# Graph layer: normalised nodes, edge MLP, sums per destination, residual added

A Trainium2 kernel in raw Bass, and a series of changes to it. Each change is traced through the code, then its result is given.

Vector and ScalarE normalise the node rows chunk by chunk: `stats` and `write_h` centre, scale and rectify a chunk in `x_sb`, with ScalarE supplying the square roots through `root`. TensorE turns the normalised rows into two node tables in DRAM, and ScalarE also keeps packed words of them in `h_tab`. A gather loop of `PERIOD` steps per cycle then fetches table rows by indirect DMA into four slots of `gath`, adds the window and edge terms, rectifies, sums per destination window and adds the result into `out_sb`. Groups of four tiles also pass through PSUM bank 6 (`ps_p`): early rows gathered straight from `x_rows`, and the tail of each cycle but the last, looked up in `h_tab`. All order between engines comes from explicit semaphores, where each wait names a count that increments attached to finished instructions or DMAs must reach.

## The inputs

The reference program's inputs, by name, type and shape:

~~~text
x: float32 [12500, 48]
src: int32 [400000]
dst: int32 [400000]
edge_attr_32: float32 [400000, 32]
L0_gnn_W1: float32 [128, 128]
L0_gnn_b1: float32 [128]
L0_gnn_W2: float32 [128, 48]
L0_gnn_b2: float32 [48]
~~~

## The kernel

This version passes the check below. Parts that the changes do not touch are left out, as marked.

~~~python
from contextlib import ExitStack
import concourse.bass as bass
from concourse import mybir
F32 = mybir.dt.float32
I32 = mybir.dt.int32
F32R = mybir.dt.float32r
ALU = mybir.AluOpType
ACT = mybir.ActivationFunctionType
AX = mybir.AxisListType
ds = bass.ds
P = 128
BANK = 512
TILES = 4
SLOTS = 4
WIN = 48
EPS = 1e-5
PAD_NODE = 64
PERIOD = 8
BLOCKS = 9
RUN_PARTS = (6, 5)
PARTS = sum(RUN_PARTS)
LOW_BITS = 12
SPLIT_BITS = 6
WORD_SHIFT = 12
FIELD_SHIFT = 24
FIELD_MARK = 1 << FIELD_SHIFT + SPLIT_BITS - 1
HT_SLOTS = 4
EARLY = 16
EARLY_A = 32
EARLY_B = 8
EARLY_C = 24
LEAD = 4
STEP_TILES = (4, 3)
TWO_STEPS = sum(STEP_TILES)
LEAD_TILES = LEAD // 2 * TWO_STEPS
GATHER_TILES = PERIOD // 2 * TWO_STEPS
CYCLE_TILES = GATHER_TILES + TILES
CYCLES = 95
EXTRA = 4
EXTRA_TILES = EXTRA // 2 * TWO_STEPS
PAD_TILES = 3
COUNT_PIECES = 16
ALL_TILES = EARLY * TILES + LEAD_TILES + CYCLES * CYCLE_TILES - TILES + EXTRA_TILES
def gnn(nc, x_rows, x_main, x_last, x_t, src_t, src_p, dst_t, dst_n, edge_t, w1, b1, w2, b2, out_t):
    feat, n_nodes = x_t.shape
    edge_feat, edge_cols = edge_t.shape
    hidden = w1.shape[1]
# ... lines 48 to 83 left out
    a_table = nc.dram_tensor("a_table", [padded, hidden], F32).ap()
    b_table = nc.dram_tensor("b_table", [padded, hidden], F32).ap()
    dst_row = nc.dram_tensor("dst_row", [P, n_tiles], F32).ap()
    key_row = nc.dram_tensor("key_row", [P, p_cols], F32).ap()
    base_row = nc.dram_tensor("base_row", [1, groups], F32).ap()
    ctx = ExitStack()
    with ctx:
        def sb(name, shape, dt=F32):
            return ctx.enter_context(nc.sbuf_tensor(name, shape, dt))
        def sem(name):
            return ctx.enter_context(nc.semaphore(name))
# ... lines 95 to 105 left out
        sums = sb("sums", [P, 2 * WIN])
        sums_p = sb("sums_p", [P, WIN])
        idx = sb("idx", [P, SLOTS, TILES], I32)
        work = sb("work", [P, node_tiles * feat])
        h_tab = sb("h_tab", [P, BLOCKS * PARTS, words], F32R)
        early_c = sb("early_c", [P, EARLY_C, feat])
        early_stat = sb("early_stat", [P, 5, early_tiles])
        p_hot_sb = sb("p_hot", [P, 2 * chunk_tiles * 2 * feat], F32R)
        early_now = sb("early_now", [P, TILES, feat])
        p_h = sb("p_h", [P, TILES, feat])
        rhs_p = sb("rhs_p", [P, hidden])
        p_b2_deg = sb("p_b2_deg", [P, feat])
        p_deg = sb("p_deg", [P, 1])
        key_sb = sb("key_sb", [P, 3, p_cols])
        key_iota = sb("key_iota", [P, BLOCKS])
        part_from = sb("part_from", [P, PARTS + 1])
        sq_sb = sb("sq_sb", [P, 16, feat])
        stat = sb("stat", [P, 5, chunk_tiles])
        ident_r = sb("ident_r", [P, P], F32R)
        h_t = sb("h_t", [h_rows, HT_SLOTS, 2 * P], F32R)
        w_raw = sb("w_raw", [h_rows, 2, hidden])
        w_ab = sb("w_ab", [h_rows, 2, 2, hidden], F32R)
        w2_sb = sb("w2_sb", [hidden, feat])
        b2_bc = sb("b2_bc", [P, feat])
# ... lines 130 to 143 left out
        gen_off = sb("gen_off", [P, gen_k])
        gen_msg = sb("gen_msg", [P, feat])
        out_sb = nodes[0:feat, 0:n_nodes]
        half_stage = chunk_tiles * 2 * hidden
        ab_stage = nodes[:, 0:2 * half_stage].rearrange("p (b j t h) -> p b j t h", b=2, j=chunk_tiles, t=2)
        win_at = 2 * half_stage
        dst_bc = nodes[e_row:e_row + WIN, win_at:win_at + SLOTS * e_cols].rearrange("p (s c) -> p s c", s=SLOTS)
        first_node = nodes[e_row:e_row + WIN, win_at + SLOTS * e_cols:win_at + SLOTS * e_cols + groups]
        bc_at = win_at + SLOTS * e_cols + groups
        base_bc = nodes[:, bc_at:bc_at + groups]
        early_at = bc_at + groups
        early_a = nodes[:, early_at:early_at + EARLY_A * feat].rearrange("p (t f) -> p t f", f=feat)
        gath_cols = gath[:].rearrange("p s t h -> p (s t h)")
        early_b = gath_cols[:, SLOTS * e_cols - EARLY_B * feat:SLOTS * e_cols].rearrange("p (t f) -> p t f", f=feat)
        assert EARLY_B * feat <= e_cols
# ... lines 159 to 163 left out
        early_h = dst_sb[:, 0:early_tiles * feat].bitcast(F32).rearrange("p (t f) -> p t f", f=feat)
        early_parts = ((early_b, 0, EARLY_B), (early_a[:, 0:16, :], EARLY_B, 16), (early_a[:, 16:32, :], EARLY_B + 16, 16),
                       (early_c[:, 0:12, :], EARLY_B + EARLY_A, 12), (early_c[:, 12:24, :], EARLY_B + EARLY_A + 12, 12))
        held = EARLY_B + EARLY_A + 12
        p_dst_bc = nodes[e_row:e_row + WIN, 0:e_cols]
        dst_nat = dst_rel[:]
        gen_oh = h_tab[:].rearrange("p q f -> p (q f)")[:, 0:gen_k * gen_cols].rearrange("p (k c) -> p k c", k=gen_k)
        x_sb = work[:].rearrange("p (j f) -> p j f", f=feat)
        x_sb_i = x_sb.bitcast(I32)
        at = 0
        def part(cols):
            nonlocal at
            at += cols
            assert at <= node_tiles * feat
            return work[:, at - cols:at]
# ... lines 179 to 197 left out
        ps = ctx.enter_context(nc.psum_tensor("ps", [P, 8, BANK], F32))
# ... lines 199 to 202 left out
        ps_out = ps[0:feat, 3, 0:2 * WIN]
        ps_sum_p = ps[:, 2, 2 * WIN:3 * WIN]
        ps_out_p = ps[0:feat, 3, 2 * WIN:3 * WIN]
        ps_cov = ps[0:1, 4, 0:1]
        ps_run = ps[:, 4:6, 0:RUN_PARTS[0] * words]
        ps_p = ps[:, 6, :]
        iota_ps = ps[:, 7, 0:WIN]
        key_iota_ps = ps[:, 7, WIN:WIN + BLOCKS]
        stores = ((0, 3), (3, 7))
        store_of = [k for k, (u0, u1) in enumerate(stores) for _ in range(u0, u1)]
        x_first, x_second, x_rest = sem("x_first"), sem("x_second"), sem("x_rest")
        x_tail, xt_in, pads_zero = sem("x_tail"), sem("xt_in"), sem("pads_zero")
        w_in, we_in, w2_in = sem("w_in"), sem("we_in"), sem("w2_in")
        dst_in, dst_nat_in, src_in = sem("dst_in"), sem("dst_nat_in"), sem("src_in")
        dst_float, dst_row_stored = sem("dst_float"), sem("dst_row_stored")
# ... lines 218 to 260 left out
        def group_of(k, it):
            if k < LEAD:
                return EARLY + k
            k -= LEAD
            c = min(k // PERIOD, cycles - 1)
            return EARLY + LEAD + c * (PERIOD + 1) + k - c * PERIOD + it * (PERIOD + 1)
        def step_tiles(k):
            return STEP_TILES[k % 2]
        def within(k):
            return k // 2 * TWO_STEPS + k % 2 * STEP_TILES[0]
        def tile_of(k, it):
            if k < LEAD:
                return early_tiles + within(k)
            k -= LEAD
            c = min(k // PERIOD, cycles - 1)
            return early_tiles + LEAD_TILES + c * CYCLE_TILES + within(k - c * PERIOD) + it * CYCLE_TILES
        def p_tile(c, it):
            return early_tiles + LEAD_TILES + GATHER_TILES + (c + it) * CYCLE_TILES
        kinds = 8
        def by_kind(rows):
            a, b = early_tiles, early_tiles + LEAD_TILES
            c = b + (cycles - 1) * CYCLE_TILES
            first, n = STEP_TILES[0], CYCLE_TILES
            early = rows[:, 0:a].rearrange("p (g t) -> p g t", t=TILES)
            lead = rows[:, a:b].rearrange("p (j t) -> p j t", t=TWO_STEPS)
            whole = rows[:, b:c].rearrange("p (c t) -> p c t", t=n)
            steps = whole[:, :, 0:GATHER_TILES].rearrange("p c (j t) -> p c j t", t=TWO_STEPS)
            last = rows[:, c:c + GATHER_TILES + EXTRA_TILES].rearrange("p (j t) -> p j t", t=TWO_STEPS)
            return (early, lead[:, :, 0:first], lead[:, :, first:], steps[:, :, :, 0:first], steps[:, :, :, first:],
                    whole[:, :, GATHER_TILES:], last[:, :, 0:first], last[:, :, first:])
        def bases_by_kind(row):
            a, b = EARLY, EARLY + LEAD
            c = b + (cycles - 1) * (PERIOD + 1)
            lead = row[:, a:b].rearrange("p (j h) -> p j h", h=2)
            whole = row[:, b:c].rearrange("p (c g) -> p c g", g=PERIOD + 1)
            steps = whole[:, :, 0:PERIOD].rearrange("p c (j h) -> p c j h", h=2)
            last = row[:, c:groups].rearrange("p (j h) -> p j h", h=2)
            return (row[:, 0:a], lead[:, :, 0], lead[:, :, 1], steps[:, :, :, 0], steps[:, :, :, 1], whole[:, :, PERIOD],
                    last[:, :, 0], last[:, :, 1])
        def fills(k, it):
            return k // SLOTS + 1 + PERIOD // SLOTS * it
        def p_group(c, it):
            return EARLY + LEAD + PERIOD + (c + it) * (PERIOD + 1)
        def place_p(c, it):
            return 2 * c + 1 + 2 * it if c < EARLY else c + EARLY + it
        def place_e(c, it):
            return 2 * c + 2 * it
        block = ctx.enter_context(nc.Block())
        @block.sync
        def _(sp):
            sp.dma_start(x_sb[:, 0:chunk_tiles, :], x_main[:, 0:chunk_tiles, :]).then_inc(x_first, 16)
            sp.dma_start(x_sb[:, chunk_tiles:2 * chunk_tiles, :], x_main[:, chunk_tiles:2 * chunk_tiles, :]
                         ).then_inc(x_second, 16)
            sp.dma_start(x_sb[:, 2 * chunk_tiles:full, :], x_main[:, 2 * chunk_tiles:full, :]).then_inc(x_rest, 16)
            sp.wait_ge(pads_zero, 1)
            for r in (0, feat):
# ... lines 317 to 319 left out
            sp.wait_ge(tail_zero, 1)
            sp.dma_start(x_sb[0:last, full, :], x_last).then_inc(x_tail, 16)
            sp.dma_start(dst_sb[:], dst_t).then_inc(dst_in, 16)
            sp.dma_start(dst_nat.bitcast(I32), dst_n).then_inc(dst_nat_in, 16)
            sp.dma_start(src_sb[:, early_tiles:n_tiles], src_t[:, early_tiles:n_tiles]).then_inc(src_in, 16)
            sp.dma_start(key_sb[:, 0, :].bitcast(I32), src_p).then_inc(src_in, 16)
            for s in range(SLOTS):
                sp.dma_start(rhs[e_row:k_rows, s, :], w1[2 * feat:2 * feat + edge_feat, :]).then_inc(we_in, 16)
            sp.dma_start(rhs_p[0:feat, :], w1[feat:2 * feat, :]).then_inc(we_in, 16)
            sp.dma_start(rhs_p[feat:e_row, :], w1[2 * feat:2 * feat + edge_feat // 2, :]).then_inc(we_in, 16)
            sp.dma_start(rhs_p[e_row + WIN:P, :], w1[2 * feat + edge_feat // 2:2 * feat + edge_feat, :]).then_inc(we_in, 16)
            sp.dma_start(w2_sb[:], w2).then_inc(w2_in, 16)
            sp.dma_start(b2_bc[:], b2.partition_broadcast(P)).then_inc(w2_in, 16)
            def load_edges(k, it, first):
                s, u = it * PERIOD + k, k % SLOTS
                if not first:
                    sp.wait_ge(z_ready, s - SLOTS + 1)
                cols = step_tiles(k) * P
                sp.dma_start(dst_bc[:, u, 0:cols], dst_flat[:, ds(tile_of(k, it) * P, cols)].partition_broadcast(WIN)
                             ).then_inc(dst_loaded[u], 16)
                sp.dma_start(lhs[e_row:k_rows, u, 0:cols], edge_t[:, ds(tile_of(k, it) * P, cols)]).then_inc(loaded[u], 16)
            def load_key(c, it, first=False):
                n = c + it
                if not first:
                    sp.wait_ge(p_hot_ready, TILES * n)
                sp.dma_start(p_key, key_flat[:, ds(n * e_cols, e_cols)].partition_broadcast(P)).then_inc(p_key_in, 16)
            for c in range(chunks):
                if c == 2:
                    sp.wait_ge(base_ready, 1)
                    sp.dma_start(base_row, base_f[:]).then_inc(base_stored, 16)
                if c == 3:
                    sp.wait_ge(base_stored, 16)
                    sp.dma_start(base_bc, base_row.partition_broadcast(P)).then_inc(base_spread, 16)
                    sp.wait_ge(dst_float, 1)
                    sp.dma_start(dst_row, dst_nat).then_inc(dst_row_stored, 16)
# ... lines 355 to 361 left out
                if c == 5:
                    sp.dma_start(out_sb[:, win_at:bc_at], x_t[:, win_at:bc_at]).then_inc(xt_in, 16)
                    sp.wait_ge(key_step, 4)
                    sp.dma_start(key_row, key_sb[:, 2, :]).then_inc(key_stored, 16)
# ... lines 366 to 369 left out
                if c == 6:
                    sp.wait_ge(key_stored, 16)
                    sp.wait_ge(words_kept, 1)
                    load_key(0, 0, True)
            def load_a(k, it):
                g, u = group_of(k, it), k % SLOTS
                base = sp.value_load(base_i[0:1, ds(g, 1)], min_val=0, max_val=n_nodes - WIN)
                sp.dma_start(rhs[0:WIN, u, :], a_table[ds(base, WIN), :]).then_inc(loaded[u], 16)
            def store_front(k):
                part = slice(k * front_piece, (k + 1) * front_piece)
# ... lines 380 to 388 left out
            def load_tail(g, tile, place, first=False):
                if not first:
                    sp.wait_ge(p_z_ready, place)
                sp.dma_start(p_dst_bc, dst_flat[:, ds(tile * P, e_cols)].partition_broadcast(WIN)).then_inc(p_dst_in, 16)
                sp.dma_start(p_lhs[feat:e_row, :], edge_t[0:edge_feat // 2, ds(tile * P, e_cols)]).then_inc(p_loaded, 16)
                sp.dma_start(p_lhs[e_row + WIN:P, :], edge_t[edge_feat // 2:edge_feat, ds(tile * P, e_cols)]
# ... lines 395 to 437 left out
                def load_tile(t):
                    sp.dma_start(gen_idx[:, 0:1], src_t[:, ds(t, 1)], allow_slow_non_contiguous=True).then_inc(g_idx_in, 16)
                    sp.dma_start(gen_idx[:, 1:2], dst_t[:, ds(t, 1)], allow_slow_non_contiguous=True).then_inc(g_idx_in, 16)
                    sp.dma_start(lhs[e_row:k_rows, 1, 0:P], edge_t[:, ds(t * P, P)]).then_inc(g_e_in, 16)
# ... lines 442 to 460 left out
        def _(pool):
            nc.gpsimd.memset(x_sb[:, full, :], 0.0).then_inc(tail_zero, 1)
            nc.gpsimd.memset(ident[:], 0.0).then_inc(ident_zero, 1)
            pool.wait_ge(ident_zero, 1)
            nc.gpsimd.affine_select(out=ident[:], in_=ident[:], compare_op=ALU.not_equal, fill=1.0, base=0,
                                    pattern=[[-1, P]], channel_multiplier=1).then_inc(ident_ready, 1)
            nc.gpsimd.memset(ones_col[:], 1.0).then_inc(ones_ready, 1)
            nc.gpsimd.iota(iota_gen[:, 0:WIN], [[1, WIN]], base=0, channel_multiplier=0,
                           allow_small_or_imprecise_dtypes=True).then_inc(iota_ready, 1)
            nc.gpsimd.iota(iota_part[:], [[0, 1]], base=0, channel_multiplier=1,
                           allow_small_or_imprecise_dtypes=True).then_inc(iota_ready, 1)
            nc.gpsimd.iota(key_iota[:], [[P, BLOCKS]], base=0, channel_multiplier=1,
                           allow_small_or_imprecise_dtypes=True).then_inc(iota_ready, 1)
            nc.gpsimd.iota(part_from[:], [[span, PARTS + 1]], base=0, channel_multiplier=0,
                           allow_small_or_imprecise_dtypes=True).then_inc(iota_ready, 1)
            pool.wait_ge(early_in, 16)
            for q, (rows, first, count) in enumerate(early_parts):
                for t in range(count):
                    pool.indirect_dma_start(rows[:, t, :], None, x_rows, bass.IndirectOffsetOnAxis(
                        ap=src_sb[:, first + t:first + t + 1], axis=0)).then_inc(early_rows[q], 16)
            for k in range(len(stores)):
                pool.wait_ge(b_stored[k][0], 16 * ((chunks + 1) // 2))
                pool.wait_ge(b_stored[k][1], 16 * (chunks // 2))
            def gather_group(k, it):
                s, u = it * PERIOD + k, k % SLOTS
                pool.wait_ge(idx_ready, s + 1)
                pool.sem_inc(waited)
                for t in range(step_tiles(k)):
                    pool.indirect_dma_start(
                        gath[:, u, t, :], None, b_table,
                        bass.IndirectOffsetOnAxis(ap=idx[:, u, t:t + 1], axis=0)).then_inc(gathered[u], 16)
            for k in range(LEAD):
                if k == SLOTS - 1:
                    pool.wait_ge(early_ready, 1)
                gather_group(k, 0)
            with pool.Fori(0, cycles) as it:
                for k in range(LEAD, LEAD + PERIOD):
                    gather_group(k, it)
            for k in range(fetched - EXTRA, fetched):
                gather_group(k, 0)
            nc.gpsimd.iota(iota_gen[:, WIN:gen_cols], [[1, gen_cols - WIN]], base=WIN, channel_multiplier=0,
                           allow_small_or_imprecise_dtypes=True).then_inc(iota_ready, 1)
            nc.gpsimd.iota(gen_off[:], [[gen_cols, gen_k]], base=0, channel_multiplier=0,
                           allow_small_or_imprecise_dtypes=True).then_inc(iota_ready, 1)
            pool.wait_ge(flag_ready, 1)
            outside = pool.value_load(flag[0:1, 0:1], min_val=0, max_val=n_edges)
            with pool.If(outside > 0):
                pool.wait_ge(summed, fetched)
                with pool.Fori(0, true_tiles) as t:
                    pool.wait_ge(g_idx_in, 32 * (t + 1))
                    pool.sem_inc(waited)
                    pool.indirect_dma_start(gen_b, None, b_table, bass.IndirectOffsetOnAxis(
                        ap=gen_idx[:, 0:1], axis=0)).then_inc(g_gathered, 16)
                    pool.indirect_dma_start(gen_a, None, a_table, bass.IndirectOffsetOnAxis(
                        ap=gen_idx[:, 1:2], axis=0)).then_inc(g_gathered, 16)
            with pool.Else():
                pool.nop()
        @block.scalar
        def _(act):
            def root(c):
                act.wait_ge(var_ready, c + 1)
                nc.scalar.activation(stat[:, 3, :], stat[:, 2, :], ACT.Sqrt).then_inc(std_ready, 1)
            def keep_hi(c):
                act.wait_ge(h_ready, c + 1)
                if c >= 2:
                    act.wait_ge(h_turned, (c - 1) * units)
                nc.scalar.copy(h_pair[:, c % 2, :, 0:feat], x_sb[:, c * chunk_tiles:(c + 1) * chunk_tiles, :]).then_inc(hi_ready, 1)
            def keep_words(c):
                part = slice(c * chunk_tiles, (c + 1) * chunk_tiles)
                act.wait_ge(packed, c + 1)
                nc.scalar.copy(h_tab[:, part, 0:feat], x_sb[:, part, :])
                nc.scalar.copy(h_tab[:, part, feat:words], pack_low[c % 2].rearrange("p (j w) -> p j w", w=whole)
                               ).then_inc(words_kept, 1)
            def take_ht(n):
                act.wait_ge(h_turned, n + 1)
                if n >= HT_SLOTS:
                    act.wait_ge(prod_ready, n - HT_SLOTS + 1)
                nc.scalar.copy(h_t[0:2 * feat, n % HT_SLOTS, :], ps_ht[:, n % 2, :]).then_inc(ht_ready, 1)
            def take_ab(c, u):
                act.wait_ge(prod_ready, c * units + u + 1)
# ... lines 541 to 543 left out
                nc.scalar.copy(ab_stage[:, c % 2, 2 * u:2 * u + 2, :, :].rearrange("p j t h -> p j (t h)"),
                               ps_ab[:, (c * units + u) % 4, :, :]).then_inc(ab_ready, 1)
            act.dma_start(src_sb[:, 0:early_tiles], src_t[:, 0:early_tiles]).then_inc(early_in, 16)
            act.wait_ge(ident_ready, 1)
            nc.scalar.copy(ident_r[:], ident[:]).then_inc(ident_copied, 1)
            root(0)
            act.wait_ge(w_in, 80)
            nc.scalar.copy(w_ab[:, 0, :, :], w_raw[:]).then_inc(w_hi_ready, 1)
            keep_hi(0)
            take_ht(0)
# ... lines 554 to 569 left out
            act.wait_ge(iota_ready, 4)
            nc.scalar.copy(iota_ps, iota_gen[:, 0:WIN]).then_inc(iota_copied, 1)
            nc.scalar.copy(key_iota_ps, key_iota[:]).then_inc(iota_copied, 1)
            act.wait_ge(w2_in, 32)
            for k in range(len(stores)):
# ... lines 575 to 577 left out
                act.wait_ge(a_stored[k][1], 16 * (chunks // 2))
            act.wait_ge(rel_ready, kinds)
            act.wait_ge(first_ready, 1)
            def take_idx(k, it):
                s, u, n = it * PERIOD + k, k % SLOTS, step_tiles(k)
                act.wait_ge(summed, s - SLOTS + 1)
                nc.scalar.copy(idx[:, u, 0:n], src_sb[:, ds(tile_of(k, it), n)]).then_inc(idx_ready, 1)
            def weigh_b2(k, it):
                s, u = it * PERIOD + k, k % SLOTS
# ... lines 587 to 593 left out
            def rectify(k, it):
                s, u = it * PERIOD + k, k % SLOTS
                act.wait_ge(z_added, s + 1)
                z = gath[:, u, 0:step_tiles(k), :]
                nc.scalar.activation(z, z, ACT.Relu).then_inc(r_ready, 1)
            def copy_sums(k, it):
                act.wait_ge(summed, it * PERIOD + k + 1)
                nc.scalar.copy(sums[:], ps_sum).then_inc(sums_copied, 1)
            def copy_sums_tail(place):
                act.wait_ge(p_summed, place + 1)
                nc.scalar.copy(sums_p[:], ps_sum_p).then_inc(p_copied, 1)
# ... lines 605 to 616 left out
            def keep_tail_h(place):
                act.wait_ge(p_dst_hot_t, place + 1)
                act.wait_ge(p_turned, place + 1)
                nc.scalar.copy(p_lhs[0:feat, :], ps_p[0:feat, :]).then_inc(p_lhs_ready, 1)
            def keep_early(c, it):
                if c:
                    act.wait_ge(p_turned, place_e(c - 1, it) + 1)
                else:
                    act.wait_ge(early_ready, 3)
                nc.scalar.copy(early_now[:], early_h[:, ds(it * TILES + c * TILES, TILES), :]).then_inc(early_kept, 1)
# ... lines 627 to 670 left out
            act.wait_ge(early_var, 4)
            nc.scalar.activation(early_stat[:, 3, 0:held], early_stat[:, 2, 0:held], ACT.Sqrt).then_inc(early_std, 1)
            keep_words(5)
            keep_words(6)
            weigh_b2(0, 0)
            rectify(0, 0)
            act.wait_ge(early_ready, 2)
            act.dma_start(out_sb[:, bc_at:n_nodes], x_t[:, bc_at:n_nodes]).then_inc(xt_in, 16)
            cycle(0, 0, first=True)
            cycle(1, 0)
# ... lines 681 to 696 left out
            with act.If(outside > 0):
                with act.Fori(0, true_tiles) as t:
                    act.wait_ge(g_step, 6 * t + 6)
                    nc.scalar.activation(gen_z, gen_z, ACT.Relu).then_inc(g_r, 1)
                    act.wait_ge(g_turned, t + 1)
                    nc.scalar.copy(gen_zt, ps[:, 1, 0:P]).then_inc(g_rt, 1)
            with act.Else():
                act.nop()
        @block.vector
        def _(dve):
            def stats(c, between=None, aside=None):
                xc = x_sb[:, c * chunk_tiles:(c + 1) * chunk_tiles, :]
                nc.vector.tensor_reduce(stat[:, 0, :], xc, AX.X, ALU.add).then_inc(stat_step, 1)
                if between is not None:
                    split_lo(between)
                dve.wait_ge(stat_step, 4 * c + 1)
                nc.vector.scalar_tensor_tensor(
                    xc, stat[:, 0, :].unsqueeze(2).to_broadcast([P, chunk_tiles, feat]), -1.0 / feat, xc,
                    ALU.mult, ALU.add).then_inc(stat_step, 1)
                dve.wait_ge(stat_step, 4 * c + 2)
                sq = sq_sb[:, 0:chunk_tiles, :]
                nc.vector.tensor_tensor(sq, xc, xc, ALU.mult).then_inc(stat_step, 1)
                dve.wait_ge(stat_step, 4 * c + 3)
                nc.vector.tensor_reduce(stat[:, 1, :], sq, AX.X, ALU.add).then_inc(stat_step, 1)
                dve.wait_ge(stat_step, 4 * c + 4)
                nc.vector.tensor_scalar(stat[:, 2, :], stat[:, 1, :], 1.0 / feat, EPS, ALU.mult, ALU.add
                                        ).then_inc(var_ready, 1)
                if aside is not None:
                    aside()
                dve.wait_ge(std_ready, c + 1)
                if c:
                    dve.wait_ge(h_ready, c)
                nc.vector.reciprocal(stat[:, 4, :], stat[:, 3, :]).then_inc(rstd_ready, 1)
            def write_h(c):
                dve.wait_ge(rstd_ready, c + 1)
                nc.vector.scalar_tensor_tensor(
                    x_sb[:, c * chunk_tiles:(c + 1) * chunk_tiles, :], x_sb[:, c * chunk_tiles:(c + 1) * chunk_tiles, :], 0.0,
                    stat[:, 4, :].unsqueeze(2).to_broadcast([P, chunk_tiles, feat]),
                    ALU.max, ALU.mult).then_inc(h_ready, 1)
            def split_lo(c):
                dve.wait_ge(hi_ready, c + 1)
                nc.vector.tensor_tensor(h_pair[:, c % 2, :, feat:2 * feat], x_sb[:, c * chunk_tiles:(c + 1) * chunk_tiles, :],
                                        h_pair[:, c % 2, :, 0:feat].bitcast(F32), ALU.subtract).then_inc(lo_ready, 1)
            def pack_words(c):
# ... lines 741 to 743 left out
                if c >= 2:
                    dve.wait_ge(words_kept, c - 1)
                if c:
                    dve.wait_ge(packed, c)
# ... lines 748 to 759 left out
                dve.wait_ge(lo_ready, c + 1)
                nc.vector.tensor_scalar(h, h, -(1 << LOW_BITS), None, ALU.bitwise_and).then_inc(pack_step, 1)
                dve.wait_ge(pack_step, done + 5)
                nc.vector.tensor_tensor(words_i, spread_i, words_i, ALU.bitwise_or).then_inc(packed, 1)
            def early_stats(q):
                xc, first, count = early_parts[q]
                part = slice(first, first + count)
                sq = sq_sb[:, 0:count, :]
                dve.wait_ge(early_rows[q], 16 * count)
                nc.vector.tensor_reduce(early_stat[:, 0, part], xc, AX.X, ALU.add).then_inc(early_step, 1)
                dve.wait_ge(early_step, 4 * q + 1)
                nc.vector.scalar_tensor_tensor(
                    xc, early_stat[:, 0, part].unsqueeze(2).to_broadcast([P, count, feat]), -1.0 / feat, xc,
                    ALU.mult, ALU.add).then_inc(early_step, 1)
                dve.wait_ge(early_step, 4 * q + 2)
                nc.vector.tensor_tensor(sq, xc, xc, ALU.mult).then_inc(early_step, 1)
                dve.wait_ge(early_step, 4 * q + 3)
                nc.vector.tensor_reduce(early_stat[:, 1, part], sq, AX.X, ALU.add).then_inc(early_step, 1)
                dve.wait_ge(early_step, 4 * q + 4)
                nc.vector.tensor_scalar(early_stat[:, 2, part], early_stat[:, 1, part], 1.0 / feat, EPS, ALU.mult, ALU.add
                                        ).then_inc(early_var, 1)
            nc.vector.memset(w_raw[:], 0.0).then_inc(pads_zero, 1)
            nc.vector.memset(h_t[2 * feat:h_rows, :, :].bitcast(F32), 1.0).then_inc(pads_zero, 1)
            nc.vector.memset(lhs[0:e_row, :, :], 0.0).then_inc(ones_ready, 1)
            dve.wait_ge(x_first, 16)
            stats(0)
# ... lines 786 to 790 left out
            def set_pair():
                nc.vector.memset(rhs[0:e_row, :, :], 0.0).then_inc(ones_ready, 1)
                nc.vector.memset(b2_deg[:], 0.0).then_inc(pair_zero, 1)
                nc.vector.memset(pair_ident[:], 0.0).then_inc(pair_zero, 1)
                dve.wait_ge(ident_ready, 1)
                dve.wait_ge(pair_zero, 2)
                nc.vector.tensor_copy(pair_ident[0:WIN, 0:WIN], ident[0:WIN, 0:WIN]).then_inc(pair_ready, 1)
                nc.vector.tensor_copy(pair_ident[e_row:e_row + WIN, WIN:2 * WIN],
                                      ident[e_row:e_row + WIN, e_row:e_row + WIN]).then_inc(pair_ready, 1)
                nc.vector.memset(h_tab[:, node_tiles:BLOCKS * PARTS, :].bitcast(F32), 0.0).then_inc(wide_zero, 1)
            stats(1, 0, set_pair)
            write_h(1)
            dve.wait_ge(x_rest, 16)
            dve.wait_ge(x_tail, 16)
            def find_bases():
                dve.wait_ge(dst_in, 16)
                for tiles, bases in zip(by_kind(dst_sb[0:1, :]), bases_by_kind(base_f[:])):
                    nc.vector.tensor_scalar(bases, tiles[..., 0], float(n_nodes - WIN), None, ALU.min).then_inc(base_step, 1)
                dve.wait_ge(base_step, kinds)
                nc.vector.tensor_copy(base_i[:], base_f[:]).then_inc(base_ready, 1)
            def float_dst():
                dve.wait_ge(dst_nat_in, 16)
                nc.vector.tensor_copy(dst_nat, dst_nat.bitcast(I32)).then_inc(dst_float, 1)
            def split_keys():
                dve.wait_ge(src_in, 32)
                src_f, part_f, key_f = key_sb[:, 0, :].bitcast(I32), key_sb[:, 1, :], key_sb[:, 2, :]
                nc.vector.tensor_scalar(part_f, src_f, 1.0 / span, 0.25 / span - 0.5, ALU.mult, ALU.add).then_inc(key_step, 1)
                dve.wait_ge(key_step, 1)
                nc.vector.tensor_scalar(part_f, part_f, float(3 << 22), None, ALU.add).then_inc(key_step, 1)
                dve.wait_ge(key_step, 2)
                nc.vector.tensor_scalar(part_f, part_f, float(3 << 22), None, ALU.subtract).then_inc(key_step, 1)
                dve.wait_ge(key_step, 3)
                nc.vector.scalar_tensor_tensor(key_f, part_f, -float(span), src_f, ALU.mult, ALU.add).then_inc(key_step, 1)
            def find_rel():
                dve.wait_ge(base_spread, 16)
                dve.wait_ge(iota_ready, 4)
                nc.vector.tensor_scalar(first_node[:], base_bc[0:WIN, :], iota_part[0:WIN, :], None, ALU.add
                                        ).then_inc(first_ready, 1)
                dve.wait_ge(dst_row_stored, 16)
                for rel, tiles, bases in zip(by_kind(dst_rel[:]), by_kind(dst_sb[:]), bases_by_kind(base_bc)):
                    nc.vector.tensor_tensor(rel, tiles, bases.unsqueeze(len(tiles.shape) - 1).to_broadcast(tiles.shape),
                                            ALU.subtract).then_inc(rel_ready, 1)
            def count_inside(q):
                a, b = q * n_tiles // COUNT_PIECES, (q + 1) * n_tiles // COUNT_PIECES
                rel, inner = dst_rel[:, a:b], inside[:, q % 2, 0:b - a]
                nc.vector.tensor_scalar(inner, rel, 0.0, None, ALU.is_ge).then_inc(inside_step, 1)
                dve.wait_ge(inside_step, 2 * q + 1)
                nc.vector.scalar_tensor_tensor(inner, rel, float(WIN), inner, ALU.is_lt, ALU.mult,
                                               accum_out=counted[:, q:q + 1]).then_inc(inside_step, 1)
            def sum_inside():
                dve.wait_ge(inside_step, 2 * COUNT_PIECES)
                nc.vector.tensor_reduce(covered[:], counted[:], AX.X, ALU.add).then_inc(inside_step, 1)
                nc.vector.tensor_reduce(late_min[:, 0:1], base_f[:, groups - late_groups:groups], AX.X, ALU.min
                                        ).then_inc(settled_step, 1)
# ... lines 845 to 855 left out
            def float_and_split():
                float_dst()
                split_keys()
            def pack_and_early():
                pack_words(0)
                early_stats(0)
            asides = {2: find_bases, 3: float_and_split, 4: pack_and_early, 5: lambda: pack_words(1), 6: lambda: pack_words(2)}
            for c in range(2, chunks):
                stats(c, c - 1, asides.get(c))
                write_h(c)
            split_lo(chunks - 1)
            find_rel()
            def write_early():
                dve.wait_ge(early_std, 1)
                nc.vector.reciprocal(early_stat[:, 4, 0:held], early_stat[:, 3, 0:held]).then_inc(early_rstd, 1)
                dve.wait_ge(early_rstd, 1)
                dve.wait_ge(rel_ready, kinds)
                for rows, first, count in ((early_b, 0, EARLY_B), (early_a, EARLY_B, EARLY_A),
                                           (early_c[:, 0:12, :], EARLY_B + EARLY_A, 12)):
                    part = slice(first, first + count)
                    nc.vector.scalar_tensor_tensor(early_h[:, part, :], rows, 0.0,
                                                   early_stat[:, 4, part].unsqueeze(2).to_broadcast([P, count, feat]),
                                                   ALU.max, ALU.mult).then_inc(early_ready, 1)
            def write_last_early():
                rows, first, count = early_parts[4]
                part = slice(first, first + count)
                dve.wait_ge(early_std, 2)
                nc.vector.reciprocal(early_stat[:, 4, part], early_stat[:, 3, part]).then_inc(early_rstd, 1)
                dve.wait_ge(early_rstd, 2)
                nc.vector.scalar_tensor_tensor(early_h[:, part, :], rows, 0.0,
                                               early_stat[:, 4, part].unsqueeze(2).to_broadcast([P, count, feat]),
                                               ALU.max, ALU.mult).then_inc(early_ready, 1)
# ... lines 888 to 895 left out
            def make_hot_t(k, it):
                s, g, u = it * PERIOD + k, group_of(k, it), k % SLOTS
                dve.wait_ge(dst_loaded[u], 16 * fills(k, it))
                dve.wait_ge(loaded[u], 32 * fills(k, it))
                if k >= SLOTS:
                    dve.wait_ge(z_ready, s - SLOTS + 1)
                    dve.wait_ge(b2_ready, s - SLOTS + 1)
                cols = step_tiles(k) * P
                nc.vector.tensor_scalar(lhs[0:WIN, u, 0:cols], dst_bc[:, u, 0:cols], first_node[:, ds(g, 1)], None,
                                        ALU.is_equal, ALU.add, accum_out=deg[:, u:u + 1]).then_inc(hott_ready, 1)
            def add_z(k, it):
                s, u = it * PERIOD + k, k % SLOTS
                dve.wait_ge(z_ready, s + 1)
                n = step_tiles(k)
                dve.wait_ge(gathered[u], 16 * n * fills(k, it))
                z = gath[:, u, 0:n, :].rearrange("p t h -> p (t h)")
                nc.vector.tensor_tensor(z, ps_z[:, k % 2, 0:n * P], z, ALU.add).then_inc(z_added, 1)
            def add_out(k, it, after_p=None, beside_p=None):
                bases = [dve.value_load(base_i[0:1, ds(group_of(k - 1 + h, it), 1)], min_val=0, max_val=n_nodes - WIN)
                         for h in range(2)]
# ... lines 916 to 920 left out
                for h in range(2):
                    if k > 1 or h:
                        dve.wait_ge(out_added, it * PERIOD + k - 1 + h)
                    nc.vector.tensor_tensor(out_sb[:, ds(bases[h], WIN)], ps_out[:, h * WIN:(h + 1) * WIN],
                                            out_sb[:, ds(bases[h], WIN)], ALU.add).then_inc(out_added, 1)
            def key_hot(t, c, it):
                n = c + it
# ... lines 928 to 933 left out
                nc.vector.tensor_tensor(
                    p_hot[:, t % 2, :, :], p_key[:, t * P:(t + 1) * P].unsqueeze(1).to_broadcast([P, BLOCKS, P]),
                    key_iota_ps.unsqueeze(2).to_broadcast([P, BLOCKS, P]), ALU.is_equal).then_inc(p_hot_ready, 1)
            def part_masks(c, it):
                n = c + it
                if c:
                    dve.wait_ge(p_mask_ready, n)
                nc.vector.tensor_tensor(
                    p_above, src_sb[:, ds(p_tile(c, it), TILES)].unsqueeze(1).to_broadcast([P, PARTS + 1, TILES]),
                    part_from[:].unsqueeze(2).to_broadcast([P, PARTS + 1, TILES]), ALU.is_ge).then_inc(p_above_ready, 1)
                dve.wait_ge(p_above_ready, n + 1)
                if c:
# ... lines 946 to 994 left out
            def add_out_tail(g, place, it, k):
                base = dve.value_load(base_i[0:1, ds(g, 1)], min_val=0, max_val=n_nodes - WIN)
                dve.wait_ge(p_folded, place + 1)
                dve.wait_ge(out_added, it * PERIOD + k + 1)
                nc.vector.tensor_tensor(out_sb[:, ds(base, WIN)], ps_out_p, out_sb[:, ds(base, WIN)], ALU.add
                                        ).then_inc(p_out_added, 1)
# ... lines 1001 to 1140 left out
        def _(pe):
# ... lines 1142 to 1190 left out
            def fold(k, it):
                pe.wait_ge(sums_copied, it * (PERIOD // 2) + k // 2 + 1)
                nc.tensor.matmul(ps_out, w2_sb[:], sums[:], start=True, stop=False)
                nc.tensor.matmul(ps_out, b2_deg[:, k // 2 % 2, :], pair_ident[:], start=False, stop=True
                                 ).then_inc(folded, 1)
            def run_p(r, c, it):
                n, t, q = c + it, r // 2, r % 2
                if r >= 2 or c:
                    pe.wait_ge(p_picked, n * runs + r - 1)
                for i in range(BLOCKS):
                    first, m = i + RUN_PARTS[0] * BLOCKS * q, RUN_PARTS[q]
                    mm = nc.tensor.matmul(
                        ps_run[:, q, 0:m * words].rearrange("p (j w) -> p j w", j=m), p_hot[:, t % 2, i, :],
                        h_tab[:, first:first + BLOCKS * (m - 1) + 1:BLOCKS, :],
                        start=(i == 0), stop=(i == BLOCKS - 1))
                mm.then_inc(p_run_done, 1)
            def turn_p(c, it):
                pe.wait_ge(p_unpacked, 2 * (c + it + 1))
                pe.sem_inc(waited)
                for t in range(TILES):
                    mm = nc.tensor.transpose(ps_p[0:feat, t * P:(t + 1) * P], p_h[:, t, :], ident[:])
                mm.then_inc(p_turned, 1)
            def turn_e(c, it):
                pe.wait_ge(early_kept, c + it + 1)
                pe.sem_inc(waited)
                for t in range(TILES):
                    mm = nc.tensor.transpose(ps_p[0:feat, t * P:(t + 1) * P], early_now[:, t, :], ident[:])
                mm.then_inc(p_turned, 1)
            def make_z_tail(place):
                pe.wait_ge(p_lhs_ready, place + 1)
                for t in range(TILES):
                    mm = nc.tensor.matmul(ps_p[:, t * P:(t + 1) * P], p_lhs[:, t * P:(t + 1) * P], rhs_p[:],
                                          start=True, stop=True)
                mm.then_inc(p_z_ready, 1)
            def make_sums_tail(place):
                pe.wait_ge(p_r_ready, place + 1)
                pe.wait_ge(p_dst_hot, place + 1)
                for t in range(TILES):
                    mm = nc.tensor.matmul(ps_sum_p, p_r[:, t, :], p_onehot[:, t, :], start=(t == 0), stop=(t == TILES - 1))
                mm.then_inc(p_summed, 1)
# ... lines 1231 to 1236 left out
            def count_all():
                pe.wait_ge(inside_step, 2 * COUNT_PIECES + 1)
                pe.wait_ge(p_picked, items * runs)
                nc.tensor.matmul(ps_cov, covered[:], ones_col[:], start=True, stop=True).then_inc(cov_summed, 1)
# ... lines 1241 to 1317 left out
_INS = ["x_rows", "x_main", "x_last", "x_t", "src_t", "src_p", "dst_t", "dst_n", "edge_t", "w1", "b1", "w2", "b2"]
# ... lines 1319 to 1333 left out
def kernel(x, src, dst, edge_attr_32, L0_gnn_W1, L0_gnn_b1, L0_gnn_W2, L0_gnn_b2):
# ... lines 1335 to 1340 left out
    for name, a in zip(_INS, given):
        arrays[f"in_{name}"] = a
        args.append(nc.dram_tensor(f"in_{name}", a.shape, mybir.dt.from_np(a.dtype), kind="ExternalInput").ap())
    out = nc.dram_tensor("out_t", given[3].shape, F32, kind="ExternalOutput").ap()
# ... lines 1345 to 1348 left out
~~~

## The check

Each version is built for the chip and then run in the instruction-level simulator with its race detector on. The run must end, and the outputs must be finite and agree with the reference within bounds. A version can fail by a data race (a PSUM bank conflict among them), a semaphore race, a deadlock, NaN or inf, wrong values, a read of memory that it has not written, or a refusal by the build. The simulator fills memory that was never written with NaN and refuses most reads of bytes that still belong to an earlier tile.

## Change 1, to the kernel above

~~~diff
--- before.py
+++ after.py
@@ -206,6 +206,10 @@
         ps_cov = ps[0:1, 4, 0:1]
         ps_run = ps[:, 4:6, 0:RUN_PARTS[0] * words]
         ps_p = ps[:, 6, :]
+        mean_ps = ps[:, 6, 0:chunk_tiles]
+        rstd_ps = ps[:, 6, chunk_tiles:2 * chunk_tiles]
+        early_mean_ps = ps[:, 6, 2 * chunk_tiles:2 * chunk_tiles + held]
+        early_rstd_ps = ps[:, 6, 2 * chunk_tiles + held:2 * chunk_tiles + 2 * held]
         iota_ps = ps[:, 7, 0:WIN]
         key_iota_ps = ps[:, 7, WIN:WIN + BLOCKS]
         stores = ((0, 3), (3, 7))
@@ -706,12 +710,12 @@
         def _(dve):
             def stats(c, between=None, aside=None):
                 xc = x_sb[:, c * chunk_tiles:(c + 1) * chunk_tiles, :]
-                nc.vector.tensor_reduce(stat[:, 0, :], xc, AX.X, ALU.add).then_inc(stat_step, 1)
+                nc.vector.tensor_reduce(mean_ps, xc, AX.X, ALU.add).then_inc(stat_step, 1)
                 if between is not None:
                     split_lo(between)
                 dve.wait_ge(stat_step, 4 * c + 1)
                 nc.vector.scalar_tensor_tensor(
-                    xc, stat[:, 0, :].unsqueeze(2).to_broadcast([P, chunk_tiles, feat]), -1.0 / feat, xc,
+                    xc, mean_ps.unsqueeze(2).to_broadcast([P, chunk_tiles, feat]), -1.0 / feat, xc,
                     ALU.mult, ALU.add).then_inc(stat_step, 1)
                 dve.wait_ge(stat_step, 4 * c + 2)
                 sq = sq_sb[:, 0:chunk_tiles, :]
@@ -726,12 +730,12 @@
                 dve.wait_ge(std_ready, c + 1)
                 if c:
                     dve.wait_ge(h_ready, c)
-                nc.vector.reciprocal(stat[:, 4, :], stat[:, 3, :]).then_inc(rstd_ready, 1)
+                nc.vector.reciprocal(rstd_ps, stat[:, 3, :]).then_inc(rstd_ready, 1)
             def write_h(c):
                 dve.wait_ge(rstd_ready, c + 1)
                 nc.vector.scalar_tensor_tensor(
                     x_sb[:, c * chunk_tiles:(c + 1) * chunk_tiles, :], x_sb[:, c * chunk_tiles:(c + 1) * chunk_tiles, :], 0.0,
-                    stat[:, 4, :].unsqueeze(2).to_broadcast([P, chunk_tiles, feat]),
+                    rstd_ps.unsqueeze(2).to_broadcast([P, chunk_tiles, feat]),
                     ALU.max, ALU.mult).then_inc(h_ready, 1)
             def split_lo(c):
                 dve.wait_ge(hi_ready, c + 1)
@@ -867,14 +871,14 @@
             find_rel()
             def write_early():
                 dve.wait_ge(early_std, 1)
-                nc.vector.reciprocal(early_stat[:, 4, 0:held], early_stat[:, 3, 0:held]).then_inc(early_rstd, 1)
+                nc.vector.reciprocal(early_rstd_ps, early_stat[:, 3, 0:held]).then_inc(early_rstd, 1)
                 dve.wait_ge(early_rstd, 1)
                 dve.wait_ge(rel_ready, kinds)
                 for rows, first, count in ((early_b, 0, EARLY_B), (early_a, EARLY_B, EARLY_A),
                                            (early_c[:, 0:12, :], EARLY_B + EARLY_A, 12)):
                     part = slice(first, first + count)
                     nc.vector.scalar_tensor_tensor(early_h[:, part, :], rows, 0.0,
-                                                   early_stat[:, 4, part].unsqueeze(2).to_broadcast([P, count, feat]),
+                                                   early_rstd_ps[:, part].unsqueeze(2).to_broadcast([P, count, feat]),
                                                    ALU.max, ALU.mult).then_inc(early_ready, 1)
             def write_last_early():
                 rows, first, count = early_parts[4]
~~~

The change places the row sums and reciprocals of `stats`, and the reciprocals of `write_early`, in columns of PSUM bank 6, which `ps_p` also names. Two things are to be checked: whether the last Vector read of `early_rstd_ps` is ordered before TensorE's first write to `ps_p`, and whether each Vector instruction that reads `mean_ps`, `rstd_ps` or `early_rstd_ps` takes only one tensor input from PSUM.

`turn_e(0, 0)` holds TensorE's transposes into `ps_p` for place 0; `place_p(0, 0)` is 1. It stands behind `pe.wait_ge(early_kept, c + it + 1)`, a wait for 1. `keep_early` raises `early_kept`, and its first trip runs `act.wait_ge(early_ready, 3)`. The three trips of `write_early` raise `early_ready` once each, on the instructions that read columns 0:8, 8:40 and 40:52 of `early_rstd_ps`. The increment in `write_last_early` comes behind them on Vector's strict FIFO, because its wait for `early_rstd` 2 needs the reciprocal of `write_early`. The chain closes on the last read.

The centering instruction takes `mean_ps` and `xc`, `write_h` takes `x_sb` and `rstd_ps`, and `write_early` takes `rows` and `early_rstd_ps`. `xc`, `x_sb` and `rows` are SBUF, and the scalars are immediates. Each instruction has one PSUM input, the limit in the Trainium skill, "PSUM — Partial Sum Buffer". Waits on `stat_step` 4c + 1, `rstd_ready` c + 1 and `early_rstd` 1 put each read after its write, and `h_ready` c keeps `rstd_ps` until `write_h` has read it.

Verdict: it passes the check.

Result: the version passed the check.

## Change 2, on top of change 1

~~~diff
--- before.py
+++ after.py
@@ -710,12 +710,12 @@
         def _(dve):
             def stats(c, between=None, aside=None):
                 xc = x_sb[:, c * chunk_tiles:(c + 1) * chunk_tiles, :]
-                nc.vector.tensor_reduce(mean_ps, xc, AX.X, ALU.add).then_inc(stat_step, 1)
+                nc.vector.tensor_reduce(stat[:, 0, :], xc, AX.X, ALU.add).then_inc(stat_step, 1)
                 if between is not None:
                     split_lo(between)
                 dve.wait_ge(stat_step, 4 * c + 1)
                 nc.vector.scalar_tensor_tensor(
-                    xc, mean_ps.unsqueeze(2).to_broadcast([P, chunk_tiles, feat]), -1.0 / feat, xc,
+                    xc, stat[:, 0, :].unsqueeze(2).to_broadcast([P, chunk_tiles, feat]), -1.0 / feat, xc,
                     ALU.mult, ALU.add).then_inc(stat_step, 1)
                 dve.wait_ge(stat_step, 4 * c + 2)
                 sq = sq_sb[:, 0:chunk_tiles, :]
@@ -768,12 +768,13 @@
             def early_stats(q):
                 xc, first, count = early_parts[q]
                 part = slice(first, first + count)
+                mean = early_mean_ps[:, part] if first < held else early_stat[:, 0, part]
                 sq = sq_sb[:, 0:count, :]
                 dve.wait_ge(early_rows[q], 16 * count)
-                nc.vector.tensor_reduce(early_stat[:, 0, part], xc, AX.X, ALU.add).then_inc(early_step, 1)
+                nc.vector.tensor_reduce(mean, xc, AX.X, ALU.add).then_inc(early_step, 1)
                 dve.wait_ge(early_step, 4 * q + 1)
                 nc.vector.scalar_tensor_tensor(
-                    xc, early_stat[:, 0, part].unsqueeze(2).to_broadcast([P, count, feat]), -1.0 / feat, xc,
+                    xc, mean.unsqueeze(2).to_broadcast([P, count, feat]), -1.0 / feat, xc,
                     ALU.mult, ALU.add).then_inc(early_step, 1)
                 dve.wait_ge(early_step, 4 * q + 2)
                 nc.vector.tensor_tensor(sq, xc, xc, ALU.mult).then_inc(early_step, 1)
~~~

The change returns the row sums of `stats` to `stat[:, 0, :]` and puts those of `early_stats` in `early_mean_ps` for parts that start below `held`. Two things are to be checked: whether every slice that `early_stats` takes of `early_mean_ps` lies within its `held` columns, and whether all Vector accesses to bank 6 are ordered before TensorE's first write to `ps_p`.

`early_parts` starts at 0, 8, 24, 40 and 52 with counts 8, 16, 16, 12 and 12, and `held` is 8 + 32 + 12 = 52. The first four parts start below 52 and take columns 0:8, 8:24, 24:40 and 40:52 of `early_mean_ps`. The fifth has `first` equal to 52, fails `first < held`, and takes `early_stat[:, 0, 52:64]` in SBUF. Every slice of the PSUM view lies within its 52 columns.

In `early_stats` the centering read of `mean` precedes `early_var` through the `early_step` waits. ScalarE's `act.wait_ge(early_var, 4)` covers the four PSUM parts and leads to `early_std` 1, on which `write_early` waits. Its three readers of `early_rstd_ps` raise `early_ready` to 3, then `keep_early` raises `early_kept`, and `turn_e` waits for it before its transposes write `ps_p`.

`rstd_ps` is last read by `write_h(chunks - 1)`. `split_lo(chunks - 1)` waits for the `hi_ready` that `keep_hi` raises after that `h_ready`, and it precedes `write_early` on Vector's queue. All bank 6 accesses are ordered.

Verdict: it passes the check.

Result: the version passed the check.

## Change 3, to the kernel above

This one passes the check and is taken as given; a later change starts from it.

~~~diff
--- before.py
+++ after.py
@@ -30,15 +30,16 @@
 EARLY_B = 8
 EARLY_C = 24
 LEAD = 4
-STEP_TILES = (4, 3)
-TWO_STEPS = sum(STEP_TILES)
-LEAD_TILES = LEAD // 2 * TWO_STEPS
-GATHER_TILES = PERIOD // 2 * TWO_STEPS
+STEP_TILES = (3, 3)
+ROUND = len(STEP_TILES)
+ROUND_TILES = sum(STEP_TILES)
+LEAD_TILES = LEAD // ROUND * ROUND_TILES
+GATHER_TILES = PERIOD // ROUND * ROUND_TILES
 CYCLE_TILES = GATHER_TILES + TILES
-CYCLES = 95
-EXTRA = 4
-EXTRA_TILES = EXTRA // 2 * TWO_STEPS
-PAD_TILES = 3
+CYCLES = 109
+EXTRA = 2
+EXTRA_TILES = EXTRA // ROUND * ROUND_TILES
+PAD_TILES = 5
 COUNT_PIECES = 16
 ALL_TILES = EARLY * TILES + LEAD_TILES + CYCLES * CYCLE_TILES - TILES + EXTRA_TILES
 def gnn(nc, x_rows, x_main, x_last, x_t, src_t, src_p, dst_t, dst_n, edge_t, w1, b1, w2, b2, out_t):
@@ -147,9 +148,12 @@
         half_stage = chunk_tiles * 2 * hidden
         ab_stage = nodes[:, 0:2 * half_stage].rearrange("p (b j t h) -> p b j t h", b=2, j=chunk_tiles, t=2)
         win_at = 2 * half_stage
-        dst_bc = nodes[e_row:e_row + WIN, win_at:win_at + SLOTS * e_cols].rearrange("p (s c) -> p s c", s=SLOTS)
-        first_node = nodes[e_row:e_row + WIN, win_at + SLOTS * e_cols:win_at + SLOTS * e_cols + groups]
-        bc_at = win_at + SLOTS * e_cols + groups
+        slot_cols = [STEP_TILES[u % ROUND] * P for u in range(SLOTS)]
+        slot_at = [win_at + sum(slot_cols[0:u]) for u in range(SLOTS)]
+        dst_bc = [nodes[e_row:e_row + WIN, slot_at[u]:slot_at[u] + slot_cols[u]] for u in range(SLOTS)]
+        first_at = win_at + sum(slot_cols)
+        first_node = nodes[e_row:e_row + WIN, first_at:first_at + groups]
+        bc_at = first_at + groups
         base_bc = nodes[:, bc_at:bc_at + groups]
         early_at = bc_at + groups
         early_a = nodes[:, early_at:early_at + EARLY_A * feat].rearrange("p (t f) -> p t f", f=feat)
@@ -265,9 +269,9 @@
             c = min(k // PERIOD, cycles - 1)
             return EARLY + LEAD + c * (PERIOD + 1) + k - c * PERIOD + it * (PERIOD + 1)
         def step_tiles(k):
-            return STEP_TILES[k % 2]
+            return STEP_TILES[k % ROUND]
         def within(k):
-            return k // 2 * TWO_STEPS + k % 2 * STEP_TILES[0]
+            return k // ROUND * ROUND_TILES + sum(STEP_TILES[0:k % ROUND])
         def tile_of(k, it):
             if k < LEAD:
                 return early_tiles + within(k)
@@ -276,27 +280,27 @@
             return early_tiles + LEAD_TILES + c * CYCLE_TILES + within(k - c * PERIOD) + it * CYCLE_TILES
         def p_tile(c, it):
             return early_tiles + LEAD_TILES + GATHER_TILES + (c + it) * CYCLE_TILES
-        kinds = 8
+        kinds = 2 + 3 * ROUND
         def by_kind(rows):
             a, b = early_tiles, early_tiles + LEAD_TILES
             c = b + (cycles - 1) * CYCLE_TILES
-            first, n = STEP_TILES[0], CYCLE_TILES
             early = rows[:, 0:a].rearrange("p (g t) -> p g t", t=TILES)
-            lead = rows[:, a:b].rearrange("p (j t) -> p j t", t=TWO_STEPS)
-            whole = rows[:, b:c].rearrange("p (c t) -> p c t", t=n)
-            steps = whole[:, :, 0:GATHER_TILES].rearrange("p c (j t) -> p c j t", t=TWO_STEPS)
-            last = rows[:, c:c + GATHER_TILES + EXTRA_TILES].rearrange("p (j t) -> p j t", t=TWO_STEPS)
-            return (early, lead[:, :, 0:first], lead[:, :, first:], steps[:, :, :, 0:first], steps[:, :, :, first:],
-                    whole[:, :, GATHER_TILES:], last[:, :, 0:first], last[:, :, first:])
+            lead = rows[:, a:b].rearrange("p (j t) -> p j t", t=ROUND_TILES)
+            whole = rows[:, b:c].rearrange("p (c t) -> p c t", t=CYCLE_TILES)
+            steps = whole[:, :, 0:GATHER_TILES].rearrange("p c (j t) -> p c j t", t=ROUND_TILES)
+            last = rows[:, c:c + GATHER_TILES + EXTRA_TILES].rearrange("p (j t) -> p j t", t=ROUND_TILES)
+            ends = [(sum(STEP_TILES[0:h]), sum(STEP_TILES[0:h + 1])) for h in range(ROUND)]
+            return ([early, whole[:, :, GATHER_TILES:]] + [lead[:, :, t0:t1] for t0, t1 in ends]
+                    + [steps[:, :, :, t0:t1] for t0, t1 in ends] + [last[:, :, t0:t1] for t0, t1 in ends])
         def bases_by_kind(row):
             a, b = EARLY, EARLY + LEAD
             c = b + (cycles - 1) * (PERIOD + 1)
-            lead = row[:, a:b].rearrange("p (j h) -> p j h", h=2)
+            lead = row[:, a:b].rearrange("p (j h) -> p j h", h=ROUND)
             whole = row[:, b:c].rearrange("p (c g) -> p c g", g=PERIOD + 1)
-            steps = whole[:, :, 0:PERIOD].rearrange("p c (j h) -> p c j h", h=2)
-            last = row[:, c:groups].rearrange("p (j h) -> p j h", h=2)
-            return (row[:, 0:a], lead[:, :, 0], lead[:, :, 1], steps[:, :, :, 0], steps[:, :, :, 1], whole[:, :, PERIOD],
-                    last[:, :, 0], last[:, :, 1])
+            steps = whole[:, :, 0:PERIOD].rearrange("p c (j h) -> p c j h", h=ROUND)
+            last = row[:, c:groups].rearrange("p (j h) -> p j h", h=ROUND)
+            return ([row[:, 0:a], whole[:, :, PERIOD]] + [lead[:, :, h] for h in range(ROUND)]
+                    + [steps[:, :, :, h] for h in range(ROUND)] + [last[:, :, h] for h in range(ROUND)])
         def fills(k, it):
             return k // SLOTS + 1 + PERIOD // SLOTS * it
         def p_group(c, it):
@@ -335,7 +339,7 @@
                 if not first:
                     sp.wait_ge(z_ready, s - SLOTS + 1)
                 cols = step_tiles(k) * P
-                sp.dma_start(dst_bc[:, u, 0:cols], dst_flat[:, ds(tile_of(k, it) * P, cols)].partition_broadcast(WIN)
+                sp.dma_start(dst_bc[u], dst_flat[:, ds(tile_of(k, it) * P, cols)].partition_broadcast(WIN)
                              ).then_inc(dst_loaded[u], 16)
                 sp.dma_start(lhs[e_row:k_rows, u, 0:cols], edge_t[:, ds(tile_of(k, it) * P, cols)]).then_inc(loaded[u], 16)
             def load_key(c, it, first=False):
@@ -901,7 +905,7 @@
                     dve.wait_ge(z_ready, s - SLOTS + 1)
                     dve.wait_ge(b2_ready, s - SLOTS + 1)
                 cols = step_tiles(k) * P
-                nc.vector.tensor_scalar(lhs[0:WIN, u, 0:cols], dst_bc[:, u, 0:cols], first_node[:, ds(g, 1)], None,
+                nc.vector.tensor_scalar(lhs[0:WIN, u, 0:cols], dst_bc[u], first_node[:, ds(g, 1)], None,
                                         ALU.is_equal, ALU.add, accum_out=deg[:, u:u + 1]).then_inc(hott_ready, 1)
             def add_z(k, it):
                 s, u = it * PERIOD + k, k % SLOTS
~~~

## Change 4, on top of change 3

~~~diff
--- before.py
+++ after.py
@@ -171,6 +171,7 @@
         held = EARLY_B + EARLY_A + 12
         p_dst_bc = nodes[e_row:e_row + WIN, 0:e_cols]
         dst_nat = dst_rel[:]
+        assert node_tiles // BLOCKS == (BLOCKS * PARTS - 1) // BLOCKS
         gen_oh = h_tab[:].rearrange("p q f -> p (q f)")[:, 0:gen_k * gen_cols].rearrange("p (k c) -> p k c", k=gen_k)
         x_sb = work[:].rearrange("p (j f) -> p j f", f=feat)
         x_sb_i = x_sb.bitcast(I32)
@@ -301,6 +302,12 @@
             last = row[:, c:groups].rearrange("p (j h) -> p j h", h=ROUND)
             return ([row[:, 0:a], whole[:, :, PERIOD]] + [lead[:, :, h] for h in range(ROUND)]
                     + [steps[:, :, :, h] for h in range(ROUND)] + [last[:, :, h] for h in range(ROUND)])
+        def spans(j0, j1):
+            cuts = [j0] + [j for j in range(j0 + 1, j1) if j % BLOCKS == 0] + [j1]
+            return list(zip(cuts[:-1], cuts[1:]))
+        def by_block(j0, j1):
+            at_j = j0 % BLOCKS * PARTS + j0 // BLOCKS
+            return h_tab[:, at_j:at_j + (j1 - j0 - 1) * PARTS + 1:PARTS, :]
         def fills(k, it):
             return k // SLOTS + 1 + PERIOD // SLOTS * it
         def p_group(c, it):
@@ -530,11 +537,13 @@
                     act.wait_ge(h_turned, (c - 1) * units)
                 nc.scalar.copy(h_pair[:, c % 2, :, 0:feat], x_sb[:, c * chunk_tiles:(c + 1) * chunk_tiles, :]).then_inc(hi_ready, 1)
             def keep_words(c):
-                part = slice(c * chunk_tiles, (c + 1) * chunk_tiles)
+                first, end = c * chunk_tiles, (c + 1) * chunk_tiles
+                low = pack_low[c % 2].rearrange("p (j w) -> p j w", w=whole)
                 act.wait_ge(packed, c + 1)
-                nc.scalar.copy(h_tab[:, part, 0:feat], x_sb[:, part, :])
-                nc.scalar.copy(h_tab[:, part, feat:words], pack_low[c % 2].rearrange("p (j w) -> p j w", w=whole)
-                               ).then_inc(words_kept, 1)
+                for j0, j1 in spans(first, end):
+                    nc.scalar.copy(by_block(j0, j1)[:, :, 0:feat], x_sb[:, j0:j1, :])
+                    m = nc.scalar.copy(by_block(j0, j1)[:, :, feat:words], low[:, j0 - first:j1 - first, :])
+                m.then_inc(words_kept, 1)
             def take_ht(n):
                 act.wait_ge(h_turned, n + 1)
                 if n >= HT_SLOTS:
@@ -801,7 +810,7 @@
                 nc.vector.tensor_copy(pair_ident[0:WIN, 0:WIN], ident[0:WIN, 0:WIN]).then_inc(pair_ready, 1)
                 nc.vector.tensor_copy(pair_ident[e_row:e_row + WIN, WIN:2 * WIN],
                                       ident[e_row:e_row + WIN, e_row:e_row + WIN]).then_inc(pair_ready, 1)
-                nc.vector.memset(h_tab[:, node_tiles:BLOCKS * PARTS, :].bitcast(F32), 0.0).then_inc(wide_zero, 1)
+                nc.vector.memset(by_block(node_tiles, BLOCKS * PARTS).bitcast(F32), 0.0).then_inc(wide_zero, 1)
             stats(1, 0, set_pair)
             write_h(1)
             dve.wait_ge(x_rest, 16)
@@ -1202,10 +1211,10 @@
                 if r >= 2 or c:
                     pe.wait_ge(p_picked, n * runs + r - 1)
                 for i in range(BLOCKS):
-                    first, m = i + RUN_PARTS[0] * BLOCKS * q, RUN_PARTS[q]
+                    first, m = i * PARTS + RUN_PARTS[0] * q, RUN_PARTS[q]
                     mm = nc.tensor.matmul(
                         ps_run[:, q, 0:m * words].rearrange("p (j w) -> p j w", j=m), p_hot[:, t % 2, i, :],
-                        h_tab[:, first:first + BLOCKS * (m - 1) + 1:BLOCKS, :],
+                        h_tab[:, first:first + m, :],
                         start=(i == 0), stop=(i == BLOCKS - 1))
                 mm.then_inc(p_run_done, 1)
             def turn_p(c, it):
~~~

The change reorders `h_tab` so that each block's parts are adjacent, splitting the copies of `keep_words` at block wraps and having `run_p` read contiguous entries. Two things are to be checked: whether `by_block` and the memset in `set_pair` fill exactly the entries that `run_p` now reads for each node tile, and whether `words_kept`, raised only by the last copy, covers all copies of a chunk.

Tile j lies in block j % 9 and part j // 9. `by_block` starts at `j0 % BLOCKS * PARTS + j0 // BLOCKS` with stride 11, and `spans` cuts wherever j is a multiple of 9, so inside a span tile j lands at 11 × (j % 9) + j // 9. `run_p` reads entries 11i + 6q + n for n below m, which are the tiles i + 9 × (6q + n), the same ones that the stride of 9 named. Tile 60 shows it: entry 6 × 11 + 6 = 72, and block 6 of run 1 begins at 72. The assert makes `node_tiles // BLOCKS` equal 98 // 9 = 10, so the tiles from `node_tiles` to 98 all lie in part 10 and cross no wrap; one strided memset fills them.

`keep_words` raises `words_kept` once per chunk, on the last of its copies. All copies are on ScalarE, whose queue the Trainium skill, "PSUM — Partial Sum Buffer", states to be strict FIFO, with an attached increment firing on completion. The count per chunk stays 1, so `pack_words`' `dve.wait_ge(words_kept, c - 1)` still protects `pack_low`.

Verdict: it passes the check.

Result: the version passed the check.

## Change 5, to the kernel above

~~~diff
--- before.py
+++ after.py
@@ -109,7 +109,6 @@
         work = sb("work", [P, node_tiles * feat])
         h_tab = sb("h_tab", [P, BLOCKS * PARTS, words], F32R)
         early_c = sb("early_c", [P, EARLY_C, feat])
-        early_stat = sb("early_stat", [P, 5, early_tiles])
         p_hot_sb = sb("p_hot", [P, 2 * chunk_tiles * 2 * feat], F32R)
         early_now = sb("early_now", [P, TILES, feat])
         p_h = sb("p_h", [P, TILES, feat])
@@ -120,7 +119,6 @@
         key_iota = sb("key_iota", [P, BLOCKS])
         part_from = sb("part_from", [P, PARTS + 1])
         sq_sb = sb("sq_sb", [P, 16, feat])
-        stat = sb("stat", [P, 5, chunk_tiles])
         ident_r = sb("ident_r", [P, P], F32R)
         h_t = sb("h_t", [h_rows, HT_SLOTS, 2 * P], F32R)
         w_raw = sb("w_raw", [h_rows, 2, hidden])
@@ -208,6 +206,11 @@
         ps_p = ps[:, 6, :]
         iota_ps = ps[:, 7, 0:WIN]
         key_iota_ps = ps[:, 7, WIN:WIN + BLOCKS]
+        stat_at = WIN + BLOCKS
+        early_stat_at = stat_at + 5 * chunk_tiles
+        stat = ps[:, 7, stat_at:early_stat_at].rearrange("p (q j) -> p q j", q=5)
+        early_stat = ps[:, 7, early_stat_at:early_stat_at + 5 * early_tiles].rearrange("p (q t) -> p q t", q=5)
+        assert early_stat_at + 5 * early_tiles <= BANK
         stores = ((0, 3), (3, 7))
         store_of = [k for k, (u0, u1) in enumerate(stores) for _ in range(u0, u1)]
         x_first, x_second, x_rest = sem("x_first"), sem("x_second"), sem("x_rest")
~~~

The change moves `stat` and `early_stat` from SBUF into PSUM bank 7, beside `iota_ps` and `key_iota_ps`. Two things are to be checked: whether every Vector instruction that reads `stat` or `early_stat` has at most one tensor input in PSUM, and whether ScalarE's accesses to bank 7, in `root`, the early `Sqrt` and the iota copies, never coincide with Vector accesses to that bank.

Centering takes `stat[:, 0, :]` or `early_stat[:, 0, part]` beside `xc`; `write_h` and `write_early` take row 4 beside `x_sb` or `rows`. Those partners are SBUF, and the `tensor_scalar` and `reciprocal` instructions have a single tensor input. None of these reads two PSUM tensors, so this place holds.

In `stats(4)` the `tensor_scalar` raises `var_ready` to 5. That releases `root(4)`, whose `Sqrt` on ScalarE reads row 2 and writes row 3 of `stat`, both in bank 7 on 128 partitions. Vector does not stop there: `aside()` comes before `dve.wait_ge(std_ready, c + 1)`, and for chunk 4 it is `pack_and_early`. Its `early_stats(0)` waits for `early_rows[0]` at 16 × 8 = 128, a count from Pool's gathers, and then its `tensor_reduce` writes `early_stat[:, 0, 0:8]`, again in bank 7.

No semaphore stands between that write and the `Sqrt`; the columns differ, but bank and quadrants are the same. The Trainium skill, "PSUM — Partial Sum Buffer", calls such an overlap of two engines a collision that can corrupt reads and drop writes, so the pair is a race.

Verdict: it fails with a data race.

Result: the version failed with a data race.

~~~text
PsumBankConflict: PSUM bank conflict (core 0): Activation READ(ps) and the earlier DVE WRITE(ps) both use PSUM bank 7, partitions 0-31, and nothing orders them: the earlier instruction is DVE instruction #68 and engine Activation is only synchronized with DVE instructions through #61. Two engines may not access one 2048-byte PSUM bank within the same 32-partition quadrant at the same time, reads included and whether or not their bytes overlap (here partitions 0-127 on DVE and 0-127 on Activation): the bank is one single-ported RAM per partition and the hardware does not arbitrate. On trn2 the NEFF runs to completion and NRT reports TRAINIUM_NC_ERROR_TYPE_PSUM_COLLISION (NRT_EXEC_COMPLETED_WITH_ERR, code 1004), a colliding read can return corrupted data and a colliding Activation or DVE write is mostly dropped; measured for every pairing of a PE write, an Activation read or write and a DVE read or write in one block, clean across quadrants and across banks. Order the two with a semaphore wait, or put them on different banks. (neuron-cc's scheduler fences such pairs, in a pass concourse does not run; Tile serializes the accesses to each PSUM bank.)
[cut]
~~~

## Change 6, on top of change 2

~~~diff
--- before.py
+++ after.py
@@ -710,12 +710,12 @@
         def _(dve):
             def stats(c, between=None, aside=None):
                 xc = x_sb[:, c * chunk_tiles:(c + 1) * chunk_tiles, :]
-                nc.vector.tensor_reduce(stat[:, 0, :], xc, AX.X, ALU.add).then_inc(stat_step, 1)
+                nc.vector.tensor_reduce(mean_ps, xc, AX.X, ALU.add).then_inc(stat_step, 1)
                 if between is not None:
                     split_lo(between)
                 dve.wait_ge(stat_step, 4 * c + 1)
                 nc.vector.scalar_tensor_tensor(
-                    xc, stat[:, 0, :].unsqueeze(2).to_broadcast([P, chunk_tiles, feat]), -1.0 / feat, xc,
+                    xc, mean_ps.unsqueeze(2).to_broadcast([P, chunk_tiles, feat]), -1.0 / feat, xc,
                     ALU.mult, ALU.add).then_inc(stat_step, 1)
                 dve.wait_ge(stat_step, 4 * c + 2)
                 sq = sq_sb[:, 0:chunk_tiles, :]
@@ -872,14 +872,14 @@
             find_rel()
             def write_early():
                 dve.wait_ge(early_std, 1)
-                nc.vector.reciprocal(early_rstd_ps, early_stat[:, 3, 0:held]).then_inc(early_rstd, 1)
+                nc.vector.reciprocal(early_stat[:, 4, 0:held], early_stat[:, 3, 0:held]).then_inc(early_rstd, 1)
                 dve.wait_ge(early_rstd, 1)
                 dve.wait_ge(rel_ready, kinds)
                 for rows, first, count in ((early_b, 0, EARLY_B), (early_a, EARLY_B, EARLY_A),
                                            (early_c[:, 0:12, :], EARLY_B + EARLY_A, 12)):
                     part = slice(first, first + count)
                     nc.vector.scalar_tensor_tensor(early_h[:, part, :], rows, 0.0,
-                                                   early_rstd_ps[:, part].unsqueeze(2).to_broadcast([P, count, feat]),
+                                                   early_stat[:, 4, part].unsqueeze(2).to_broadcast([P, count, feat]),
                                                    ALU.max, ALU.mult).then_inc(early_ready, 1)
             def write_last_early():
                 rows, first, count = early_parts[4]
~~~

The change puts the row sums of `stats` in `mean_ps` and has `write_early` both write and read its reciprocals in `early_stat[:, 4, :]`. Two things are to be checked: whether the `reciprocal` in `write_early` fills every column its later instructions read, and whether the accesses to `mean_ps`, `rstd_ps` and `early_mean_ps` all finish before TensorE first writes `ps_p`.

`nc.vector.reciprocal(early_stat[:, 4, 0:held], early_stat[:, 3, 0:held])` writes columns 0 to 52, since `held` is 8 + 32 + 12. The loop reads row 4 at 0:8, 8:40 and 40:52, which is that range exactly. `dve.wait_ge(early_rstd, 1)` stands between the write and the reads, and row 3 is filled over the same 52 columns by the `Sqrt` that raises `early_std`.

`early_stats` uses `early_mean_ps` for the four parts that start below 52; each centering read precedes its `early_var` through the `early_step` waits. The `Sqrt` waits for `early_var` 4, so `early_std` 1, on which `write_early` waits, follows all four.

`mean_ps` is read before each chunk's `var_ready`, and `rstd_ps` is last read by `write_h(chunks - 1)`, ahead of `split_lo(chunks - 1)`, which waits on the `hi_ready` that `keep_hi` raises after that `h_ready`. `write_early` comes behind both on Vector's queue. Its `early_ready` 3 lets `keep_early` raise `early_kept`, for which `turn_e` waits before writing `ps_p`.

Verdict: it passes the check.

Result: the version passed the check.
